# A change to a kernel

A Trainium2 kernel in raw Bass. Each change is traced through the code before it is run; then its result is given, and at the end why.

## The inputs

From the reference program:

~~~python
kernel_name = 'mk_adj_ffn_d1_adj_r2_56a2d4'
~~~

The reference program's inputs, by name, type and shape:

~~~text
x: float32 [8, 1024, 128]
adj: float32 [8, 1024, 1024]
nodemask: float32 [8, 1024]
L0_gnn_weight: float32 [5, 128, 128]
L0_gnn_w_ih: float32 [384, 128]
L0_gnn_w_hh: float32 [384, 128]
L0_gnn_b_ih: float32 [384]
L0_gnn_b_hh: float32 [384]
L0_ffn_Wr: float32 [128, 8]
L0_ffn_br: float32 [8]
L0_ffn_W1: float32 [8, 128, 256]
L0_ffn_b1: float32 [8, 256]
L0_ffn_W2: float32 [8, 256, 128]
L0_ffn_b2: float32 [8, 128]
L0_ffn_gamma: float32 [128]
L0_ffn_beta: float32 [128]
~~~

## The kernel

This version passes the check below. Parts that the changes do not touch are left out, as marked.

~~~python
from contextlib import ExitStack
import concourse.bass as bass
from concourse import mybir
ALU = mybir.AluOpType
ACT = mybir.ActivationFunctionType
F32 = mybir.dt.float32
F32R = mybir.dt.float32r
U8 = mybir.dt.uint8
U32 = mybir.dt.uint32
AX_X = mybir.AxisListType.X
P = 128
LN_EPS = 1e-5
TOP_K = 2
# ... lines 14 to 16 left out
def build_gnn_ffn(nc, x, adj, nodemask, gnn_w, w_ih, w_hh, b_ih, b_hh, Wr, br, W1, b1, W2, b2, gamma, beta, out):
    B, N, D = x.shape
    LAYERS = gnn_w.shape[0]
    E, _, F = W1.shape
    KB = N // P
    HW = N // 2
    HK = KB // 2
    G = 3 * D
    PAIRS = B // 2
# ... lines 26 to 29 left out
    FB = F // P
    UNITS = 2 * TOP_K * FB
    CAPACITY = float(-(-B * N * 5 // (4 * E)))
    assert D == P and HW == 512 and CHUNKS == SLOTS * (LAYERS - 1) and FB == 2 and UNITS == 8 and PAIRS >= 2
    wc_dram = nc.dram_tensor("wc_dram", [LAYERS, P, 2 * G], F32, kind="Internal").ap()
    x1_dram = nc.dram_tensor("x1_dram", [B, N, D], F32, kind="Internal").ap()
    z_dram = nc.dram_tensor("z_dram", [B, N, D], F32, kind="Internal").ap()
    def batch(t, b):
        return t.rearrange("b (k p) d -> b p k d", p=P)[b]
    adj_rows = adj.rearrange("b i j -> (b i) j")
    with ExitStack() as whole:
        def alloc_in(stack, space):
            return lambda name, shape, dt=F32: stack.enter_context(space(name, shape, dt))
        def sem_in(stack):
            return lambda name: stack.enter_context(nc.semaphore(name))
        sb = alloc_in(whole, nc.sbuf_tensor)
        sem = sem_in(whole)
# ... lines 47 to 52 stand in the diff
            eng.sem_inc(waits_passed, 1)
        def token_stats(dve, blocks, src, stat6, mv, step_sem, step, done_sem):
            if not (isinstance(step, int) and step == 1):
                dve.wait_ge(done_sem, step - 1)
            for k in range(blocks):
                ins = nc.vector.bn_stats(stat6[:, k, :], src[:, k, :])
            ins.then_inc(step_sem, 1)
            dve.wait_ge(step_sem, step)
            detach(dve)
            for k in range(blocks):
                ins = nc.vector.bn_aggr(mv[:, k, :], stat6[:, k, :])
            ins.then_inc(done_sem, 1)
        def inverse_deviation(pool, mv, rstd, stats_sem, stats_count, step_sem, step, done_sem):
            pool.wait_ge(stats_sem, stats_count)
            detach(pool)
            blocks = mv.shape[1]
            nc.gpsimd.tensor_scalar(rstd[:, 0:blocks], mv[:, :, 1], LN_EPS, None, ALU.add).then_inc(step_sem, 1)
            pool.wait_ge(step_sem, step)
            nc.gpsimd.tensor_tensor(rstd[:, 0:blocks], rstd[:, 0:blocks], neg_half[:, 0:blocks], ALU.pow).then_inc(done_sem, 1)
# ... lines 72 to 83 left out
        with ExitStack() as phase1:
            sb = alloc_in(phase1, nc.sbuf_tensor)
            sem = sem_in(phase1)
# ... lines 87 to 91 left out
            hT = [sb(f"hT{n}", [P, N]) for n in range(2)]
            hT_hi = [sb(f"hT_hi{n}", [P, N], F32R) for n in range(2)]
            hT_lo = [sb(f"hT_lo{n}", [P, N], F32R) for n in range(2)]
            nat_hi = [sb(f"nat_hi{n}", [P, KB, D], F32R) for n in range(2)]
# ... lines 96 to 103 stand in the diff
            gate_z = [sb(f"gate_z{h}", [P, HW]) for h in range(2)]
# ... lines 105 to 111 stand in the diff
            rstd_first = sb("rstd_first", [P, KB])
            a_first = [exact(a_next[:, 4 * r:4 * r + 4, :]).rearrange("p c n -> p (c n)") for r in range(4)] + [a_raw[:, r] for r in range(2)]
# ... lines 114 to 118 left out
            stats_step, stats_done, norm_step = sem("stats_step"), sem("stats_done"), sem("norm_step")
            ln1_done = [sem(f"ln1_done{n}") for n in range(2)]
            xbuf_loaded = [sem(f"xbuf_loaded{n}") for n in range(2)]
            def compare_first(c):
                nc.vector.tensor_scalar(a_mat[c // KB][:, c % KB, :], a_first[c % 6], 0.0, None, ALU.not_equal).then_inc(a_compared, 1)
            with ExitStack() as stage0:
# ... lines 125 to 139 left out
                def _(sp):
                    sp.dma_start(w_ih_nat[:], w_ih.rearrange("(g p) d -> p g d", p=P)).then_inc(w_loaded, 16)
                    sp.dma_start(w_hh_nat[:], w_hh.rearrange("(g p) d -> p g d", p=P)).then_inc(w_loaded, 16)
                    sp.dma_start(w_nat[:], gnn_w.rearrange("l d e -> d l e")).then_inc(w_loaded, 16)
                    for lane in range(2):
                        sp.dma_start(xn[lane][:], batch(x, lane)).then_inc(x_loaded[lane], 16)
                    for c in range(CHUNKS - 2):
                        if c >= 6:
                            sp.wait_ge(a_compared, c - 5)
                        sp.dma_start(a_first[c % 6], adj_rows[c * P:(c + 1) * P, :]).then_inc(first_loaded[c % 6], 16)
                @block.scalar
                def _(act):
                    act.dma_start(mask_nat[:], nodemask.rearrange("b (k p) -> (b k) p", p=P)).then_inc(mask_loaded, 16)
                    with nc.allow_non_contiguous_dma(reason="384 bias values, one per partition"):
                        act.dma_start(bias_ih[:], b_ih.rearrange("(g p) -> p g", p=P)).then_inc(bias_loaded, 16)
                        act.dma_start(bias_hh[:], b_hh.rearrange("(g p) -> p g", p=P)).then_inc(bias_loaded, 16)
                    act.wait_ge(transposed, 2)
                    nc.scalar.activation(w_hhT[:, 0:G], ps_hh[:], ACT.Copy).then_inc(hi_done, 1)
                    for n in range(LAYERS):
                        act.wait_ge(wc_done, n + 1)
                        nc.scalar.activation(wc_split[n][:, 0:G], ps_wc[n % 2][:], ACT.Copy).then_inc(hi_done, 1)
                        act.wait_ge(wc_lo_done, n + 1)
                        if n == 0:
                            nc.scalar.activation(w_cur[1][:], w_cur[0][:], ACT.Copy).then_inc(w_cur_loaded[1], 16)
                            act.sem_inc(w_cur_loaded[0], 16)
                        act.dma_start(wc_dram[n], exact(wc_split[n])).then_inc(wc_stored, 16)
                @block.gpsimd
# ... lines 167 to 176 stand in the diff
                @block.tensor
                def _(pe):
# ... lines 179 to 230 left out
            with ExitStack() as stage1:
                ps1, sem = alloc_in(stage1, nc.psum_tensor), sem_in(stage1)
                ps_agg = [ps1(f"ps_agg{h}", [P, HW]) for h in range(2)]
# ... lines 234 to 244 left out
                hT_hi_done = [sem(f"hT_hi_done{n}") for n in range(2)]
# ... lines 246 to 251 stand in the diff
                def hblocks(h):
                    return slice(h * HK, (h + 1) * HK)
# ... lines 254 to 258 left out
                def _(sp):
# ... lines 260 to 292 left out
                            weights(1, 0, S_PAIR * (p + 1))
# ... lines 294 to 306 stand in the diff
                        pool.dma_start(batch(x1_dram, b), xbuf[lane][:]).then_inc(x1z_stored, 16)
                        norm_apply(pool, KB, xbuf[lane], z_nat, mv2[lane], rstd, stats_done, number + 1,
# ... lines 309 to 311 left out
                        pool.dma_start(batch(z_dram, b), z_nat[:]).then_inc(x1z_stored, 16)
                        nc.gpsimd.tensor_tensor(z_fold[:], z_nat[:, 0:HK, :], z_nat[:, HK:KB, :], ALU.add).then_inc(fold_step, 1)
                        pool.wait_ge(fold_step, 3 * b + 1)
                        nc.gpsimd.tensor_tensor(z_fold[:, 0:2, :], z_fold[:, 0:2, :], z_fold[:, 2:4, :], ALU.add).then_inc(fold_step, 1)
                        pool.wait_ge(fold_step, 3 * b + 2)
# ... lines 317 to 324 stand in the diff
                    with pool.Fori(0, PAIRS - 1) as p:
                        for lane in range(2):
                            number = 4 * p + 2 + lane
                            norm_apply(pool, KB, xn[lane], xn[lane], mv1[lane], rstd, stats_done, number + 1,
# ... lines 329 to 337 stand in the diff
                        for k in range(HK):
                            tr = nc.tensor.transpose(ps_t[h][:, k * P:(k + 1) * P], xn[lane][:, h * HK + k, :], ident[:])
# ... lines 340 to 386 left out
                    def slot(p, l, q, edge="", last=False):
# ... lines 388 to 391 left out
                        def turn_result():
# ... lines 393 to 401 left out
                            if edge == "tail" and q == 3:
                                if last:
                                    pe.wait_ge(x1_done, 4 * p + 1)
# ... lines 405 to 411 stand in the diff
                            pe.wait_ge(ln1_done[1], p + 1)
# ... lines 413 to 419 left out
                        if edge == "tail" and q >= 2 and not last:
                            pe.wait_ge(x1_done, 4 * p - 1 + q)
# ... lines 422 to 444 left out
                    with pe.Fori(0, PAIRS - 1) as p:
                        pair(p, False)
# ... lines 447 to 454 stand in the diff
                        nc.scalar.activation(nat_hi[lane][:, hblocks(h), :], xn[lane][:, hblocks(h), :],
# ... lines 456 to 526 left out
                def _(dve):
# ... lines 528 to 530 left out
                    def new_x_features(lane, h, n):
                        dve.wait_ge(hT_hi_done[lane], 2 * n + 2)
                        nc.vector.tensor_tensor(hT_lo[lane][:, half(h)], ps_t[h][:], exact(hT_hi[lane][:, half(h)]),
                                                ALU.subtract).then_inc(hT_ready[lane], 1)
                    def final_state(p, lane, h):
                        if h == 0:
                            dve.wait_ge(xbuf_loaded[lane], 16 * p + 16)
                            detach(dve)
                        for k in range(HK):
                            x_block = xbuf[lane][:, h * HK + k, :]
                            ins = nc.vector.scalar_tensor_tensor(x_block, ps_t[h][:, k * P:(k + 1) * P],
# ... lines 542 to 547 stand in the diff
                        lane, h = q // 2, q % 2
                        before_lane, before_h = before(q)
                        at_start = isinstance(p, int) and p == 0 and edge == "head"
                        if not (edge == "tail" and q == 3 and last):
# ... lines 552 to 557 stand in the diff
                        dve.wait_ge(in_mm, s + 1)
                        dve.wait_ge(cand_done, s + 1)
                        nc.vector.tensor_tensor(cand[h][:], ps_in[:], cand[h][:], ALU.add).then_inc(pre_done, 1)
# ... lines 561 to 579 left out
                        if edge == "tail" and not last:
                            dve.wait_ge(agg_done, 4 * t + 2 * lane + 2)
                            nc.vector.tensor_copy(a_mat[lane][:, 4 * h + 2:4 * h + 4, :],
                                                  a_next[:, KB * lane + 4 * h + 2:KB * lane + 4 * h + 4, :]).then_inc(a_dve[lane], 1)
# ... lines 584 to 593 stand in the diff
                            dve.wait_ge(x1_done, 4 * p)
                            token_stats(dve, KB, xbuf[1], stat6, mv2[1], stats_step, 4 * p + 2, stats_done)
                        dve.wait_ge(n_act, s + 1)
                        nc.vector.tensor_tensor(diff[:], hT[lane][:, half(h)], cand[h][:], ALU.subtract).then_inc(diff_done, 1)
                        dve.wait_ge(z_act, s + 1)
                        dve.wait_ge(diff_done, s + 1)
                        nc.vector.tensor_tensor(gate_z[h][:], gate_z[h][:], diff[:], ALU.mult).then_inc(zd_done, 1)
                        dve.wait_ge(zd_done, s + 1)
                        nc.vector.tensor_tensor(hT[lane][:, half(h)], cand[h][:], gate_z[h][:], ALU.add).then_inc(h_done, 1)
# ... lines 603 to 624 left out
                    for c in range(KB, CHUNKS):
# ... lines 626 to 629 left out
                        if c == KB + 3:
                            dve.wait_ge(agg_hi_done, 1)
                            nc.vector.tensor_tensor(agg_lo[0][:], ps_agg[0][:], exact(agg_hi[0][:]), ALU.subtract).then_inc(agg_split, 1)
# ... lines 633 to 637 left out
                    with dve.Fori(0, PAIRS - 1) as p:
                        pair(p, False)
# ... lines 640 to 649 stand in the diff
            w_raw = [sb(f"w_raw{i}", [P, TOP_K, 2 * F]) for i in range(2)]
            w_hi = [sb(f"w_hi{i}", [P, TOP_K, 2 * F], F32R) for i in range(2)]
            w_lo = [sb(f"w_lo{i}", [P, TOP_K, 2 * F], F32R) for i in range(2)]
            z_in = [sb(f"z_in{i}", [P, KB, D]) for i in range(2)]
            z_res = [sb(f"z_res{i}", [P, KB, D]) for i in range(2)]
            x_res = [sb(f"x_res{i}", [P, KB, D]) for i in range(2)]
# ... lines 656 to 664 left out
            b1_sel = sb("b1_sel", [P, FB, C])
            b2_mix = sb("b2_mix", [P, B])
            top_w_all = sb("top_w_all", [P, C])
            gamma_all, beta_all = sb("gamma_all", [P, D]), sb("beta_all", [P, D])
            expert_row = sb("expert_row", [1, C], U32)
# ... lines 670 to 803 stand in the diff
            w_raw_loaded = [sem(f"w_raw_loaded{i}") for i in range(2)]
# ... lines 805 to 808 left out
            y_mm, y_copied, yt_done, res_added, res_step, res_stats = (
# ... lines 810 to 815 stand in the diff
            def following(bt):
# ... lines 817 to 825 left out
            def hblocks(h):
                return slice(h * HK, (h + 1) * HK)
# ... lines 828 to 841 left out
            def _(sp):
# ... lines 843 to 849 left out
                def refill(bt):
# ... lines 851 to 856 left out
                    sp.dma_start(z_in[parity][:], batch(z_dram, number(bt) + 2)).then_inc(z_in_loaded[parity], 16)
                def store(bt, h):
                    sp.wait_ge(out_step, 4 * (2 * number(bt) + h) + 4)
                    sp.dma_start(batch(out, number(bt))[:, hblocks(h), :], res[h][:]).then_inc(out_stored[h], 16)
                def residuals(bt):
# ... lines 862 to 873 stand in the diff
                        refill((i + 1, parity))
# ... lines 875 to 885 left out
            def _(pool):
                def split_first_weights(bt):
                    parity = bt[1]
                    for k in range(TOP_K):
                        pool.wait_ge(w_hi_done, 2 * number(bt) + k + 1)
                        nc.gpsimd.tensor_tensor(w_lo[parity][:, k, 0:F], w_raw[parity][:, k, 0:F], exact(w_hi[parity][:, k, 0:F]),
                                                ALU.subtract).then_inc(w1_split, 1)
                def finish(bt, h):
# ... lines 894 to 897 left out
                    inverse_deviation(pool, mvb[h], rstdb[h], res_stats, n + 1, out_step, 4 * n + 1, rstd_done)
                    pool.wait_ge(x_res_loaded[parity], 16 * i + 16)
                    nc.gpsimd.tensor_tensor(x_half, x_half, beta_all[:].unsqueeze(1).to_broadcast(shape), ALU.add).then_inc(out_step, 1)
                    pool.wait_ge(out_normed, n + 1)
# ... lines 902 to 907 stand in the diff
                    for parity in range(2):
# ... lines 909 to 915 left out
            def _(pe):
# ... lines 917 to 943 left out
                def second_product(bt, u):
# ... lines 945 to 951 left out
                    mm = nc.tensor.matmul(ps_y[h][:], w_l, g_hi[u % 4][:], start=False, stop=(u % 4 == 3))
                    if u % 4 == 3:
                        mm.then_inc(y_mm, 1)
                def step(bt, u, last):
                    if not (last and u + 3 >= UNITS):
                        first_product(*ahead(bt, u, 3))
                    second_product(bt, u)
                    if u == 1 and not is_first(bt):
                        features_to_tokens(previous(bt), 1)
                    if u == 2 and not last:
                        tokens_to_features(following(bt), 0)
                    if u == 5:
# ... lines 964 to 970 stand in the diff
                first_product((0, 0), 2)
# ... lines 972 to 974 left out
            def _(act):
                def round_tokens(bt, h):
                    act.wait_ge(zt_done, 2 * number(bt) + h + 1)
                    nc.scalar.activation(zT_hi[:, half(h)], ps_zt[:], ACT.Copy).then_inc(zt_hi_done, 1)
                def copy_mixture(bt, h):
                    act.wait_ge(y_mm, 2 * number(bt) + h + 1)
                    detach(act)
                    nc.scalar.activation(yT[h][:], ps_y[h][:], ACT.Identity,
                                         bias=b2_mix[:, bass.ds(number(bt), 1)]).then_inc(y_copied, 1)
# ... lines 984 to 1002 left out
                def step(bt, u, last):
                    if not (last and u + 2 >= UNITS):
                        activate(*ahead(bt, u, 2))
                    if u == 0 and not is_first(bt):
                        copy_mixture(previous(bt), 1)
                    if u in (1, 2) and not last:
                        round_weights(following(bt), u - 1)
                    if u == 3 and not last:
                        round_tokens(following(bt), 0)
                    if u == 4:
# ... lines 1013 to 1021 stand in the diff
                steps(act, step)
                copy_mixture(LAST_BATCH, 1)
            @block.vector
            def _(dve):
                def split_tokens(bt, h):
                    dve.wait_ge(zt_hi_done, 2 * number(bt) + h + 1)
                    nc.vector.tensor_tensor(zT_lo[:, half(h)], ps_zt[:], exact(zT_hi[:, half(h)]), ALU.subtract).then_inc(zt_split, 1)
# ... lines 1029 to 1056 left out
                def step(bt, u, last):
# ... lines 1058 to 1067 left out
                    if u == 3 and not last:
                        split_tokens(following(bt), 0)
                    if u == 6:
# ... lines 1071 to 1079 stand in the diff
                steps(dve, step)
                apply_norm(LAST_BATCH, 0)
# ... lines 1082 to 1099 left out
~~~

## The check

Each version is built for the chip and then run in the instruction-level simulator with its race detector on. The run must end, and the outputs must be finite and agree with the reference within bounds. A version can fail by a data race, a semaphore race, a deadlock, NaN or inf, wrong values, a read of memory that it has not written, or a refusal by the build. The simulator fills memory that was never written with NaN and refuses most reads of bytes that still belong to an earlier tile.

## Change 1, to the kernel above

~~~diff
--- before.py
+++ after.py
@@ -47,6 +47,18 @@
         ident = sb("ident", [P, P])
         zsum = sb("zsum", [P, B, D])
         neg_half = sb("neg_half", [P, KB])
+        ones, minus_ones = sb("ones", [P, P]), sb("minus_ones", [P, P])
+        iota_e = sb("iota_e", [B, E])
+        xbuf = [sb(f"xbuf{n}", [P, KB, D]) for n in range(2)]
+        xn = [sb(f"xn{n}", [P, KB, D]) for n in range(2)]
+        mv2 = [sb(f"mv2_{n}", [P, KB, 2]) for n in range(2)]
+        rstd_last = [sb(f"rstd_last{n}", [P, KB]) for n in range(2)]
+        mean_rstd = [sb(f"mean_rstd{n}", [P, KB]) for n in range(2)]
+        sumT = sb("sumT", [P, B])
+        Wr_sb, br_row = sb("Wr_sb", [P, E]), sb("br_row", [1, E])
+        b1_sb, b2_sb = sb("b1_sb", [E, F]), sb("b2_sb", [E, D])
+        gb_row = sb("gb_row", [1, 2, D])
+        params_loaded, wr_scaled = sem("params_loaded"), sem("wr_scaled")
         ident_zero, ident_ready, consts_ready = sem("ident_zero"), sem("ident_ready"), sem("consts_ready")
         waits_passed = sem("waits_passed")
         def detach(eng):
@@ -96,8 +108,6 @@
             nat_lo = [sb(f"nat_lo{n}", [P, KB, D], F32R) for n in range(2)]
             agg_hi = [sb(f"agg_hi{h}", [P, HW], F32R) for h in range(2)]
             agg_lo = [sb(f"agg_lo{h}", [P, HW], F32R) for h in range(2)]
-            xbuf = [sb(f"xbuf{n}", [P, KB, D]) for n in range(2)]
-            xn = [sb(f"xn{n}", [P, KB, D]) for n in range(2)]
             z_nat = sb("z_nat", [P, KB, D])
             z_fold = sb("z_fold", [P, HK, D])
             cand = [sb(f"cand{h}", [P, HW]) for h in range(2)]
@@ -105,7 +115,6 @@
             diff = sb("diff", [P, HW])
             stat6 = sb("stat6", [P, KB, 6])
             mv1 = [sb(f"mv1_{n}", [P, KB, 2]) for n in range(2)]
-            mv2 = [sb(f"mv2_{n}", [P, KB, 2]) for n in range(2)]
             rstd = sb("rstd", [P, KB])
             bias_ih, bias_hh, bias_rz = sb("bias_ih", [P, 3]), sb("bias_hh", [P, 3]), sb("bias_rz", [P, 2])
             mask_tok = sb("mask_tok", [P, B * KB])
@@ -167,10 +176,14 @@
                 def _(pool):
                     nc.gpsimd.memset(ident[:], 0.0).then_inc(ident_zero, 1)
                     nc.gpsimd.memset(neg_half[:], -0.5).then_inc(consts_ready, 1)
+                    nc.gpsimd.memset(ones[:], 1.0).then_inc(consts_ready, 1)
+                    nc.gpsimd.memset(minus_ones[:], -1.0).then_inc(consts_ready, 1)
+                    nc.gpsimd.iota(iota_e[:], pattern=[[1, E]], base=0, channel_multiplier=0,
+                                   allow_small_or_imprecise_dtypes=True).then_inc(consts_ready, 1)
                     pool.wait_ge(ident_zero, 1)
                     nc.gpsimd.affine_select(out=ident[:], in_=ident[:], compare_op=ALU.not_equal, fill=1.0, base=0,
                                             pattern=[[-1, P]], channel_multiplier=1).then_inc(ident_ready, 1)
-                    pool.wait_ge(consts_ready, 1)
+                    pool.wait_ge(consts_ready, 4)
                     inverse_deviation(pool, mv1[0], rstd_first, stats_done, 1, norm_step, 1, norm_step)
                     norm_apply(pool, KB, xn[1], xn[1], mv1[1], rstd, stats_done, 2, norm_step, 3, ln1_done[1])
                     pool.wait_ge(ln1_done[1], 1)
@@ -246,6 +259,8 @@
                 hT_ready = [sem(f"hT_ready{n}") for n in range(2)]
                 x1_done, ln2_done, fold_step = sem("x1_done"), sem("ln2_done"), sem("fold_step")
                 x1z_stored = sem("x1z_stored")
+                last_stat_step, last_stats, last_step = sem("last_stat_step"), sem("last_stats"), sem("last_step")
+                sums_done, sums_copied, x_last_stored = sem("sums_done"), sem("sums_copied"), sem("x_last_stored")
                 block = stage1.enter_context(nc.Block())
                 def half(h):
                     return slice(h * HW, (h + 1) * HW)
@@ -294,13 +309,21 @@
                     for c in range(CHUNKS - 2, CHUNKS):
                         sp.wait_ge(a_compared, c - 5)
                         sp.dma_start(a_first[c % 6], adj_rows[c * P:(c + 1) * P, :]).then_inc(first_loaded[c % 6], 16)
+                    for dst, src in ((Wr_sb[:], Wr), (br_row[:], br.rearrange("(o e) -> o e", o=1)), (b1_sb[:], b1), (b2_sb[:], b2),
+                                     (gb_row[:, 0, :], gamma.rearrange("(o d) -> o d", o=1)),
+                                     (gb_row[:, 1, :], beta.rearrange("(o d) -> o d", o=1))):
+                        sp.dma_start(dst, src).then_inc(params_loaded, 16)
                     sp.wait_ge(wc_stored, 16 * LAYERS)
                     with sp.Fori(0, PAIRS - 1) as p:
                         pair(p, False)
                     pair(PAIRS - 1, True)
+                    for lane in range(2):
+                        sp.wait_ge(x1_done, 4 * (PAIRS - 1) + 2 * lane + 2)
+                        sp.dma_start(batch(x1_dram, B - 2 + lane), xbuf[lane][:]).then_inc(x_last_stored, 16)
+                    sp.wait_ge(x_last_stored, 32)
                 @block.gpsimd
                 def _(pool):
-                    def norm_out(p, lane, number, last):
+                    def norm_out(p, lane, number):
                         b = 2 * p + lane
                         pool.wait_ge(x1_done, 2 * b + 2)
                         detach(pool)
@@ -317,8 +340,7 @@
                         nc.gpsimd.tensor_tensor(zsum[:, b, :], z_fold[:, 0, :], z_fold[:, 1, :], ALU.add).then_inc(fold_step, 1)
                         pool.wait_ge(x1z_stored, 32 * b + 32)
                         pool.wait_ge(fold_step, 3 * b + 3)
-                        if not last:
-                            pool.dma_start(xbuf[lane][:], batch(x, b + 2)).then_inc(xbuf_loaded[lane], 16)
+                        pool.dma_start(xbuf[lane][:], batch(x, b + 2)).then_inc(xbuf_loaded[lane], 16)
                     pool.wait_ge(first_loaded[(CHUNKS - 1) % 6], 16 * ((CHUNKS - 1) // 6 + 1))
                     for lane in range(2):
                         pool.dma_start(xbuf[lane][:], batch(x, lane)).then_inc(xbuf_loaded[lane], 16)
@@ -329,9 +351,16 @@
                                        norm_step, 2 * number + 1, ln1_done[lane])
                             pool.wait_ge(ln1_done[lane], p + 2)
                         for lane in range(2):
-                            norm_out(p, lane, 4 * p + 4 + lane, False)
-                    for lane in range(2):
-                        norm_out(PAIRS - 1, lane, 4 * PAIRS - 2 + lane, True)
+                            norm_out(p, lane, 4 * p + 4 + lane)
+                    pool.wait_ge(params_loaded, 96)
+                    nc.gpsimd.tensor_scalar(Wr_sb[:], Wr_sb[:], 1.0 / N, None, ALU.mult).then_inc(wr_scaled, 1)
+                    for n in range(4):
+                        lane, h = n // 2, n % 2
+                        inverse_deviation(pool, mv2[lane][:, hblocks(h), :], rstd_last[lane][:, hblocks(h)], last_stats, n + 1,
+                                          last_step, 3 * n + 1, last_step)
+                        pool.wait_ge(last_step, 3 * n + 2)
+                        nc.gpsimd.tensor_tensor(mean_rstd[lane][:, hblocks(h)], mv2[lane][:, hblocks(h), 0],
+                                                rstd_last[lane][:, hblocks(h)], ALU.mult).then_inc(last_step, 1)
                 @block.tensor
                 def _(pe):
                     def x_to_features(lane, h):
@@ -405,7 +434,11 @@
                                 else:
                                     pe.wait_ge(hT_ready[0], 2 * t + 3)
                             state_to_tokens(s, q)
-                        gates(s, t, q, very_first, turn_result)
+                        if last and edge == "tail" and q == 3:
+                            gates(s, t, q, False, lambda: None)
+                            turn_result()
+                        else:
+                            gates(s, t, q, very_first, turn_result)
                         if edge == "head" and q < 2:
                             if not (isinstance(p, int) and p == 0):
                                 pe.wait_ge(x1_done, 4 * p - 1 + q)
@@ -447,8 +480,24 @@
                         slot(p + 1, 0, 0, "head")
                         slot(p + 1, 0, 1, "head")
                     pair(PAIRS - 1, True)
+                    pe.wait_ge(fold_step, 3 * (B - 2))
+                    pe.wait_ge(consts_ready, 4)
+                    for b in range(B - 2):
+                        mm = nc.tensor.matmul(ps_agg[1][:, b:b + 1], zsum[:, b, :], ones[:, 0:1], start=True, stop=True)
+                    mm.then_inc(sums_done, 1)
                     pe.wait_ge(x1_done, 4 * PAIRS - 2)
                     state_to_tokens(S_PAIR * PAIRS, 0)
+                    for lane in range(2):
+                        col = B * lane
+                        for k in range(KB):
+                            if k % HK == 0:
+                                pe.wait_ge(last_step, 3 * (2 * lane + k // HK) + 3)
+                            nc.tensor.matmul(ps_agg[0][:, col:col + 1], xbuf[lane][:, k, :], rstd_last[lane][:, k:k + 1],
+                                             start=(k == 0), stop=(k == KB - 1))
+                        for h in range(2):
+                            mm = nc.tensor.matmul(ps_agg[0][:, col + 1:col + 1 + HK], minus_ones[:], mean_rstd[lane][:, hblocks(h)],
+                                                  start=(h == 0), stop=(h == 1))
+                        mm.then_inc(sums_done, 1)
                 @block.scalar
                 def _(act):
                     def new_x_tokens(lane, h):
@@ -542,6 +591,11 @@
                                                                  mask_tok[:, bass.ds((2 * p + lane) * KB + h * HK + k, 1)],
                                                                  x_block, ALU.mult, ALU.add)
                         ins.then_inc(x1_done, 1)
+                    def half_stats(n):
+                        lane, h = n // 2, n % 2
+                        dve.wait_ge(x1_done, 4 * (PAIRS - 1) + n + 1)
+                        token_stats(dve, HK, xbuf[lane][:, hblocks(h), :], stat6, mv2[lane][:, hblocks(h), :],
+                                    last_stat_step, n + 1, last_stats)
                     def slot(p, l, q, edge="", last=False):
                         t = LAYERS * p + l
                         s = SLOTS * t + q
@@ -552,6 +606,9 @@
                             dve.wait_ge(agg_hi_done, s + 2)
                             nc.vector.tensor_tensor(agg_lo[1 - h][:], ps_agg[1 - h][:], exact(agg_hi[1 - h][:]),
                                                     ALU.subtract).then_inc(agg_split, 1)
+                        if edge == "tail" and q == 2 and last:
+                            dve.wait_ge(stats_done, 4 * PAIRS - 2)
+                            half_stats(0)
                         dve.wait_ge(r_act, s + 1)
                         dve.wait_ge(hn_mm, s + 1)
                         nc.vector.scalar_tensor_tensor(cand[h][:], ps_hn[:], bias_hh[:, 2:3], cand[h][:], ALU.add, ALU.mult).then_inc(cand_done, 1)
@@ -584,10 +641,9 @@
                         if edge == "" and isinstance(l, int) and not last:
                             dve.wait_ge(xn_loaded[h], 16 * p + 16)
                             token_stats(dve, KB, xn[h], stat6, mv1[h], stats_step, 4 * p + 3 + h, stats_done)
-                        if edge == "tail" and q == 3:
-                            number = 4 * p + (2 if last else 4)
+                        if edge == "tail" and q == 3 and not last:
                             dve.wait_ge(x1_done, 4 * p + 2)
-                            token_stats(dve, KB, xbuf[0], stat6, mv2[0], stats_step, number + 1, stats_done)
+                            token_stats(dve, KB, xbuf[0], stat6, mv2[0], stats_step, 4 * p + 5, stats_done)
                         if edge == "head" and q == 1 and not at_start:
                             for n in range(2):
                                 dve.wait_ge(a_act[n], 2 * p)
@@ -640,10 +696,16 @@
                         slot(p + 1, 0, 0, "head")
                         slot(p + 1, 0, 1, "head")
                     pair(PAIRS - 1, True)
+                    half_stats(1)
+                    half_stats(2)
                     dve.wait_ge(trans_done, S_PAIR * PAIRS)
                     final_state(PAIRS - 1, 1, 1)
-                    dve.wait_ge(x1_done, 4 * PAIRS)
-                    token_stats(dve, KB, xbuf[1], stat6, mv2[1], stats_step, 4 * PAIRS, stats_done)
+                    half_stats(3)
+                    dve.wait_ge(sums_done, 1)
+                    nc.vector.tensor_copy(sumT[:, 0:B - 2], ps_agg[1][:, 0:B - 2]).then_inc(sums_copied, 1)
+                    dve.wait_ge(sums_done, 3)
+                    nc.vector.tensor_reduce(sumT[:, B - 2:B], ps_agg[0][:, 0:2 * B].rearrange("p (l c) -> p l c", c=B)[:, :, 0:HK + 1],
+                                            AX_X, ALU.add).then_inc(sums_copied, 1)
         with ExitStack() as phase2:
             sb, ps, sem = alloc_in(phase2, nc.sbuf_tensor), alloc_in(phase2, nc.psum_tensor), sem_in(phase2)
             C = B * TOP_K
@@ -670,134 +732,17 @@
             z_in_loaded = [sem(f"z_in_loaded{i}") for i in range(2)]
             z_res_loaded = [sem(f"z_res_loaded{i}") for i in range(2)]
             x_res_loaded = [sem(f"x_res_loaded{i}") for i in range(2)]
-            row_loaded = sem("row_loaded")
-            with ExitStack() as routing:
-                sbr, psr, semr = alloc_in(routing, nc.sbuf_tensor), alloc_in(routing, nc.psum_tensor), sem_in(routing)
-                Wr_sb, br_row = sbr("Wr_sb", [P, E]), sbr("br_row", [1, E])
-                b1_sb, b2_sb = sbr("b1_sb", [E, F]), sbr("b2_sb", [E, D])
-                gb_row = sbr("gb_row", [1, 2, D])
-                ones = sbr("ones", [E, P])
-                mean_w = sbr("mean_w", [P, 1])
-                meanT = sbr("meanT", [P, B])
-                iota_e = sbr("iota_e", [B, E])
-                logits, rw, rw2, e2 = (sbr(n, [B, E]) for n in ("logits", "rw", "rw2", "e2"))
-                peak, total, inv_total = sbr("peak", [B, 4]), sbr("total", [B, 4]), sbr("inv_total", [B, 4])
-                load, over, quot = (sbr(n, [B, E]) for n in ("load", "over", "quot"))
-                top, top_i, top_f = sbr("top", [B, 8]), sbr("top_i", [B, 8], U32), sbr("top_f", [B, 8])
-                onehot, w_dense = sbr("onehot", [B, TOP_K, E]), sbr("w_dense", [B, E])
-                top_e, top_w = sbr("top_e", [B, TOP_K]), sbr("top_w", [B, TOP_K])
-                w_diag = sbr("w_diag", [B, TOP_K, B])
-                oh_T, wd_T = sbr("oh_T", [E, C]), sbr("wd_T", [E, B])
-                ps_mean, ps_small = psr("ps_mean", [P, B]), psr("ps_small", [P, 512])
-                ps_load, ps_t8 = psr("ps_load", [P, 512]), psr("ps_t8", [P, 512])
-                ps_sel, ps_bc = psr("ps_sel", [P, 512]), psr("ps_bc", [P, 512])
-                params_loaded = semr("params_loaded")
-                pe_step, act_step, dve_step, pool_step = (semr(n) for n in ("pe_step", "act_step", "dve_step", "pool_step"))
-                block = routing.enter_context(nc.Block())
-                @block.sync
-                def _(sp):
-                    for dst, src in ((Wr_sb[:], Wr), (br_row[:], br.rearrange("(o e) -> o e", o=1)), (b1_sb[:], b1), (b2_sb[:], b2),
-                                     (gb_row[:, 0, :], gamma.rearrange("(o d) -> o d", o=1)),
-                                     (gb_row[:, 1, :], beta.rearrange("(o d) -> o d", o=1))):
-                        sp.dma_start(dst, src).then_inc(params_loaded, 16)
-                    for i in range(2):
-                        sp.dma_start(z_in[i][:], batch(z_dram, i)).then_inc(z_in_loaded[i], 16)
-                    for i in range(2):
-                        sp.dma_start(z_res[i][:], batch(z_dram, i)).then_inc(z_res_loaded[i], 16)
-                        sp.dma_start(x_res[i][:], batch(x1_dram, i)).then_inc(x_res_loaded[i], 16)
-                    sp.wait_ge(dve_step, 17)
-                    for k in range(TOP_K):
-                        sp.dma_start(expert_row[:, k * B:(k + 1) * B].rearrange("o (b c) -> o b c", c=1),
-                                     top_i[:, k:k + 1]).then_inc(row_loaded, 16)
-                    sp.wait_ge(row_loaded, 16 * TOP_K)
-                @block.gpsimd
-                def _(pool):
-                    nc.gpsimd.memset(mean_w[:], 1.0 / N).then_inc(pool_step, 1)
-                    nc.gpsimd.memset(ones[:], 1.0).then_inc(pool_step, 1)
-                    nc.gpsimd.iota(iota_e[:], pattern=[[1, E]], base=0, channel_multiplier=0,
-                                   allow_small_or_imprecise_dtypes=True).then_inc(pool_step, 1)
-                @block.tensor
-                def _(pe):
-                    pe.wait_ge(pool_step, 3)
-                    for b in range(B):
-                        mm = nc.tensor.matmul(ps_mean[:, b:b + 1], zsum[:, b, :], mean_w[:], start=True, stop=True)
-                    mm.then_inc(pe_step, 1)
-                    pe.wait_ge(params_loaded, 96)
-                    nc.tensor.matmul(ps_bc[:, 256:384], ones[0:1, :], gb_row[:, 0, :], start=True, stop=True)
-                    nc.tensor.matmul(ps_bc[:, 384:512], ones[0:1, :], gb_row[:, 1, :], start=True, stop=True).then_inc(pe_step, 1)
-                    pe.wait_ge(dve_step, 1)
-                    nc.tensor.matmul(ps_small[0:B, 0:E], meanT[:], Wr_sb[:], start=True, stop=False)
-                    nc.tensor.matmul(ps_small[0:B, 0:E], ones[0:1, 0:B], br_row[:], start=False, stop=True).then_inc(pe_step, 1)
-                    pe.wait_ge(dve_step, 5)
-                    nc.tensor.matmul(ps_load[0:B, 0:E], ones[:, 0:B], rw[:], start=True, stop=True).then_inc(pe_step, 1)
-                    pe.wait_ge(dve_step, 25)
-                    for k in range(TOP_K):
-                        nc.tensor.transpose(ps_t8[0:E, k * B:(k + 1) * B], onehot[:, k, :], ident[0:B, 0:B])
-                    nc.tensor.transpose(ps_t8[0:E, C:C + B], w_dense[:], ident[0:B, 0:B]).then_inc(pe_step, 1)
-                    pe.wait_ge(dve_step, 27)
-                    for f in range(FB):
-                        nc.tensor.matmul(ps_sel[:, f * C:(f + 1) * C], b1_sb[:, f * P:(f + 1) * P], oh_T[:], start=True, stop=True)
-                    nc.tensor.matmul(ps_sel[:, FB * C:FB * C + B], b2_sb[:], wd_T[:], start=True, stop=True)
-                    nc.tensor.matmul(ps_bc[:, 0:C], ones[:], w_diag[:].rearrange("b k c -> b (k c)"), start=True,
-                                     stop=True).then_inc(pe_step, 1)
-                @block.scalar
-                def _(act):
-                    act.wait_ge(dve_step, 3)
-                    nc.scalar.activation(rw[:], logits[:], ACT.Exp, bias=peak[:, 0:1], accum_out=total[:, 0:1]).then_inc(act_step, 1)
-                    act.wait_ge(dve_step, 13)
-                    nc.scalar.activation(e2[:], rw2[:], ACT.Exp, bias=peak[:, 1:2], accum_out=total[:, 1:2]).then_inc(act_step, 1)
-                    act.wait_ge(dve_step, 18)
-                    nc.scalar.activation(top_e[:], top[:, 0:TOP_K], ACT.Exp, bias=peak[:, 2:3], accum_out=total[:, 2:3]).then_inc(act_step, 1)
-                @block.vector
-                def _(dve):
-                    def step(ins, n):
-                        ins.then_inc(dve_step, 1)
-                        dve.wait_ge(dve_step, n)
-                    dve.wait_ge(pe_step, 1)
-                    step(nc.vector.tensor_copy(meanT[:], ps_mean[:]), 1)
-                    dve.wait_ge(pe_step, 3)
-                    step(nc.vector.tensor_copy(logits[:], ps_small[0:B, 0:E]), 2)
-                    step(nc.vector.tensor_reduce(peak[:, 0:1], logits[:], AX_X, ALU.max, negate=True), 3)
-                    dve.wait_ge(act_step, 1)
-                    step(nc.vector.reciprocal(inv_total[:, 0:1], total[:, 0:1]), 4)
-                    step(nc.vector.tensor_scalar(rw[:], rw[:], inv_total[:, 0:1], None, ALU.mult), 5)
-                    dve.wait_ge(pe_step, 4)
-                    step(nc.vector.tensor_scalar(load[:], ps_load[0:B, 0:E], float(N), CAPACITY, ALU.mult, ALU.max), 6)
-                    step(nc.vector.reciprocal(quot[:], load[:]), 7)
-                    step(nc.vector.tensor_scalar(over[:], load[:], CAPACITY, None, ALU.is_gt), 8)
-                    step(nc.vector.scalar_tensor_tensor(quot[:], quot[:], CAPACITY, over[:], ALU.mult, ALU.mult), 9)
-                    step(nc.vector.tensor_scalar(over[:], over[:], -1.0, 1.0, ALU.mult, ALU.add), 10)
-                    step(nc.vector.tensor_tensor(quot[:], quot[:], over[:], ALU.add), 11)
-                    step(nc.vector.tensor_tensor(rw2[:], rw[:], quot[:], ALU.mult), 12)
-                    step(nc.vector.tensor_reduce(peak[:, 1:2], rw2[:], AX_X, ALU.max, negate=True), 13)
-                    dve.wait_ge(act_step, 2)
-                    step(nc.vector.reciprocal(inv_total[:, 1:2], total[:, 1:2]), 14)
-                    step(nc.vector.tensor_scalar(rw2[:], e2[:], inv_total[:, 1:2], None, ALU.mult), 15)
-                    step(nc.vector.max(top[:], rw2[:]), 16)
-                    step(nc.vector.max_index(top_i[:], top[:], rw2[:]), 17)
-                    step(nc.vector.tensor_scalar(peak[:, 2:3], top[:, 0:1], -1.0, None, ALU.mult), 18)
-                    step(nc.vector.tensor_copy(top_f[:], top_i[:]), 19)
-                    dve.wait_ge(act_step, 3)
-                    step(nc.vector.reciprocal(inv_total[:, 2:3], total[:, 2:3]), 20)
-                    step(nc.vector.tensor_scalar(top_w[:], top_e[:], inv_total[:, 2:3], None, ALU.mult), 21)
-                    dve.wait_ge(pool_step, 3)
-                    for k in range(TOP_K):
-                        ins = nc.vector.tensor_scalar(onehot[:, k, :], iota_e[:], top_f[:, k:k + 1], None, ALU.is_equal)
-                    step(ins, 22)
-                    for k in range(TOP_K):
-                        ins = nc.vector.tensor_scalar(w_diag[:, k, :], ident[0:B, 0:B], top_w[:, k:k + 1], None, ALU.mult)
-                    step(ins, 23)
-                    step(nc.vector.tensor_scalar(w_dense[:], onehot[:, 0, :], top_w[:, 0:1], None, ALU.mult), 24)
-                    step(nc.vector.scalar_tensor_tensor(w_dense[:], onehot[:, 1, :], top_w[:, 1:2], w_dense[:], ALU.mult, ALU.add), 25)
-                    dve.wait_ge(pe_step, 5)
-                    step(nc.vector.tensor_copy(oh_T[:], ps_t8[0:E, 0:C]), 26)
-                    step(nc.vector.tensor_copy(wd_T[:], ps_t8[0:E, C:C + B]), 27)
-                    dve.wait_ge(pe_step, 6)
-                    nc.vector.tensor_copy(b1_sel[:].rearrange("p f c -> p (f c)"), ps_sel[:, 0:FB * C])
-                    nc.vector.tensor_copy(b2_mix[:], ps_sel[:, FB * C:FB * C + B])
-                    nc.vector.tensor_copy(top_w_all[:], ps_bc[:, 0:C])
-                    nc.vector.tensor_copy(gamma_all[:], ps_bc[:, 256:384])
-                    step(nc.vector.tensor_copy(beta_all[:], ps_bc[:, 384:512]), 28)
+            logit_max, total, inv_total = (sb(n, [B, 3]) for n in ("logit_max", "total", "inv_total"))
+            rw, rw2, e2, quot = (sb(n, [B, E]) for n in ("rw", "rw2", "e2", "quot"))
+            top, top_i, top_f = sb("top", [B, 8]), sb("top_i", [B, 8], U32), sb("top_f", [B, 8])
+            onehot, w_dense = sb("onehot", [B, TOP_K, E]), sb("w_dense", [B, E])
+            top_e, top_w = sb("top_e", [B, TOP_K]), sb("top_w", [B, TOP_K])
+            w_diag = sb("w_diag", [B, TOP_K, B])
+            oh_T, wd_T = sb("oh_T", [E, C]), sb("wd_T", [E, B])
+            warm = sb("warm", [1, 1])
+            pe_step, act_step, dve_step = (sem(n) for n in ("pe_step", "act_step", "dve_step"))
+            z_last_done = [sem(f"z_last_done{n}") for n in range(2)]
+            z_last_stored = sem("z_last_stored")
             ps_l1 = [ps(f"ps_l1_{i}", [P, HW]) for i in range(4)]
             ps_y = [ps(f"ps_y{h}", [P, HW]) for h in range(2)]
             ps_zt, ps_yt = ps("ps_zt", [P, HW]), ps("ps_yt", [P, HW])
@@ -810,6 +755,8 @@
                 sem(n) for n in ("y_mm", "y_copied", "yt_done", "res_added", "res_step", "res_stats"))
             out_step, rstd_done, out_normed = sem("out_step"), sem("rstd_done"), sem("out_normed")
             out_stored = [sem(f"out_stored{h}") for h in range(2)]
+            ps_logits, ps_load, ps_rows, ps_t8 = (ps_l1[i] for i in range(4))
+            ps_sel, ps_bc = ps_y
             block = phase2.enter_context(nc.Block())
             def number(bt):
                 return 2 * bt[0] + bt[1]
@@ -862,12 +809,22 @@
                     parity = bt[1]
                     sp.dma_start(z_res[parity][:], batch(z_dram, number(bt) + 2)).then_inc(z_res_loaded[parity], 16)
                     sp.dma_start(x_res[parity][:], batch(x1_dram, number(bt) + 2)).then_inc(x_res_loaded[parity], 16)
+                for i in range(2):
+                    sp.dma_start(z_in[i][:], batch(z_dram, i)).then_inc(z_in_loaded[i], 16)
+                for i in range(2):
+                    sp.dma_start(z_res[i][:], batch(z_dram, i)).then_inc(z_res_loaded[i], 16)
+                    sp.dma_start(x_res[i][:], batch(x1_dram, i)).then_inc(x_res_loaded[i], 16)
                 for h in range(2):
                     sp.sem_inc(out_stored[h], 16)
+                sp.wait_ge(dve_step, 14)
                 gather((0, 0))
                 gather((0, 1))
+                for n in (1, 0):
+                    sp.wait_ge(z_last_done[n], 1)
+                    sp.dma_start(batch(z_dram, B - 2 + n), xn[n][:]).then_inc(z_last_stored, 16)
                 refill((0, 0))
                 refill((0, 1))
+                sp.wait_ge(z_last_stored, 32)
                 with sp.Fori(0, B // 2 - 2) as i:
                     for parity in range(2):
                         store((i, parity), 0)
@@ -902,6 +859,10 @@
                     nc.gpsimd.tensor_tensor(res[h][:], res[h][:], gamma_all[:].unsqueeze(1).to_broadcast(shape), ALU.mult).then_inc(out_step, 1)
                     pool.wait_ge(out_step, 4 * n + 3)
                     nc.gpsimd.tensor_tensor(res[h][:], res[h][:], x_half, ALU.add).then_inc(out_step, 1)
+                for k in range(KB):
+                    ins = nc.gpsimd.tensor_scalar(xn[0][:, k, :], xbuf[0][:, k, :], mv2[0][:, k, 0:1], rstd_last[0][:, k:k + 1],
+                                                  ALU.subtract, ALU.mult)
+                ins.then_inc(z_last_done[0], 1)
                 split_first_weights((0, 0))
                 split_first_weights((0, 1))
                 with pool.Fori(0, B // 2 - 1) as i:
@@ -964,7 +925,28 @@
                         features_to_tokens(bt, 0)
                     if u == 6 and not last:
                         tokens_to_features(following(bt), 1)
+                pe.wait_ge(wr_scaled, 1)
+                nc.tensor.matmul(ps_logits[0:B, 0:E], sumT[:], Wr_sb[:], start=True, stop=False)
+                nc.tensor.matmul(ps_logits[0:B, 0:E], ones[0:1, 0:B], br_row[:], start=False, stop=True).then_inc(pe_step, 1)
+                nc.tensor.matmul(ps_bc[:, 256:384], ones[0:1, :], gb_row[:, 0, :], start=True, stop=True)
+                nc.tensor.matmul(ps_bc[:, 384:512], ones[0:1, :], gb_row[:, 1, :], start=True, stop=True).then_inc(pe_step, 1)
+                pe.wait_ge(dve_step, 3)
+                nc.tensor.matmul(ps_load[0:B, 0:E], ones[0:B, 0:B], rw[:], start=True, stop=True).then_inc(pe_step, 1)
                 tokens_to_features((0, 0), 0)
+                pe.wait_ge(dve_step, 12)
+                for k in range(TOP_K):
+                    mm = nc.tensor.matmul(ps_rows[0:1, k * B:(k + 1) * B], top_f[:, k:k + 1], ident[0:B, 0:B], start=True, stop=True)
+                mm.then_inc(pe_step, 1)
+                pe.wait_ge(dve_step, 20)
+                for k in range(TOP_K):
+                    nc.tensor.transpose(ps_t8[0:E, k * B:(k + 1) * B], onehot[:, k, :], ident[0:B, 0:B])
+                nc.tensor.transpose(ps_t8[0:E, C:C + B], w_dense[:], ident[0:B, 0:B]).then_inc(pe_step, 1)
+                nc.tensor.matmul(ps_bc[:, 0:C], ones[0:B, :], w_diag[:].rearrange("b k c -> b (k c)"), start=True, stop=True)
+                pe.wait_ge(dve_step, 22)
+                for f in range(FB):
+                    nc.tensor.matmul(ps_sel[:, f * C:(f + 1) * C], b1_sb[:, f * P:(f + 1) * P], oh_T[:], start=True, stop=True)
+                nc.tensor.matmul(ps_sel[:, FB * C:FB * C + B], b2_sb[:], wd_T[:], start=True, stop=True).then_inc(pe_step, 1)
+                pe.wait_ge(dve_step, 23)
                 first_product((0, 0), 0)
                 first_product((0, 0), 1)
                 tokens_to_features((0, 0), 1)
@@ -1013,9 +995,18 @@
                         copy_mixture(bt, 0)
                     if u == 7 and not last:
                         round_tokens(following(bt), 1)
+                act.wait_ge(dve_step, 1)
+                nc.scalar.activation(rw[:], ps_logits[0:B, 0:E], ACT.Exp, bias=logit_max[:, 0:1],
+                                     accum_out=total[:, 0:1]).then_inc(act_step, 1)
+                round_tokens((0, 0), 0)
+                act.wait_ge(dve_step, 7)
+                nc.scalar.activation(e2[:], rw2[:], ACT.Exp, bias=logit_max[:, 1:2], accum_out=total[:, 1:2]).then_inc(act_step, 1)
+                act.wait_ge(dve_step, 13)
+                nc.scalar.activation(top_e[:], top[:, 0:TOP_K], ACT.Exp, bias=logit_max[:, 2:3], accum_out=total[:, 2:3]).then_inc(act_step, 1)
+                nc.scalar.activation(warm[:], ones[0:1, 0:1], ACT.Gelu).then_inc(act_step, 1)
+                act.wait_ge(dve_step, 23)
                 for k in range(TOP_K):
                     round_weights((0, 0), k)
-                round_tokens((0, 0), 0)
                 activate((0, 0), 0)
                 round_tokens((0, 0), 1)
                 activate((0, 0), 1)
@@ -1071,9 +1062,60 @@
                         add_residual(bt, 0)
                     if u == 7 and not last:
                         split_tokens(following(bt), 1)
+                def step_done(ins, n):
+                    ins.then_inc(dve_step, 1)
+                    dve.wait_ge(dve_step, n)
+                def last_z(blocks):
+                    for k in blocks:
+                        ins = nc.vector.tensor_scalar(xn[1][:, k, :], xbuf[1][:, k, :], mv2[1][:, k, 0:1], rstd_last[1][:, k:k + 1],
+                                                      ALU.subtract, ALU.mult)
+                    return ins
+                dve.wait_ge(pe_step, 1)
+                step_done(nc.vector.tensor_reduce(logit_max[:, 0:1], ps_logits[0:B, 0:E], AX_X, ALU.max, negate=True), 1)
+                last_z(range(0, 2))
+                dve.wait_ge(act_step, 1)
+                step_done(nc.vector.reciprocal(inv_total[:, 0:1], total[:, 0:1]), 2)
+                step_done(nc.vector.tensor_scalar(rw[:], rw[:], inv_total[:, 0:1], None, ALU.mult), 3)
+                last_z(range(2, 3))
+                dve.wait_ge(pe_step, 3)
+                step_done(nc.vector.reciprocal(quot[:], ps_load[0:B, 0:E]), 4)
+                step_done(nc.vector.tensor_scalar(quot[:], quot[:], CAPACITY / N, 1.0, ALU.mult, ALU.min), 5)
+                step_done(nc.vector.tensor_tensor(rw2[:], rw[:], quot[:], ALU.mult), 6)
+                step_done(nc.vector.tensor_reduce(logit_max[:, 1:2], rw2[:], AX_X, ALU.max, negate=True), 7)
+                split_tokens((0, 0), 0)
+                dve.wait_ge(act_step, 2)
+                step_done(nc.vector.reciprocal(inv_total[:, 1:2], total[:, 1:2]), 8)
+                step_done(nc.vector.tensor_scalar(rw2[:], e2[:], inv_total[:, 1:2], None, ALU.mult), 9)
+                step_done(nc.vector.max(top[:], rw2[:]), 10)
+                step_done(nc.vector.max_index(top_i[:], top[:], rw2[:]), 11)
+                step_done(nc.vector.tensor_copy(top_f[:], top_i[:]), 12)
+                step_done(nc.vector.tensor_scalar(logit_max[:, 2:3], top[:, 0:1], -1.0, None, ALU.mult), 13)
+                dve.wait_ge(pe_step, 4)
+                step_done(nc.vector.tensor_copy(expert_row[:], ps_rows[0:1, 0:C]), 14)
+                dve.wait_ge(act_step, 3)
+                step_done(nc.vector.reciprocal(inv_total[:, 2:3], total[:, 2:3]), 15)
+                step_done(nc.vector.tensor_scalar(top_w[:], top_e[:], inv_total[:, 2:3], None, ALU.mult), 16)
+                for k in range(TOP_K):
+                    ins = nc.vector.tensor_scalar(onehot[:, k, :], iota_e[:], top_f[:, k:k + 1], None, ALU.is_equal)
+                step_done(ins, 17)
+                for k in range(TOP_K):
+                    ins = nc.vector.tensor_scalar(w_diag[:, k, :], ident[0:B, 0:B], top_w[:, k:k + 1], None, ALU.mult)
+                step_done(ins, 18)
+                step_done(nc.vector.tensor_scalar(w_dense[:], onehot[:, 0, :], top_w[:, 0:1], None, ALU.mult), 19)
+                step_done(nc.vector.scalar_tensor_tensor(w_dense[:], onehot[:, 1, :], top_w[:, 1:2], w_dense[:], ALU.mult, ALU.add), 20)
+                last_z(range(3, 5))
+                dve.wait_ge(pe_step, 5)
+                step_done(nc.vector.tensor_copy(oh_T[:], ps_t8[0:E, 0:C]), 21)
+                step_done(nc.vector.tensor_copy(wd_T[:], ps_t8[0:E, C:C + B]), 22)
+                last_z(range(5, KB)).then_inc(z_last_done[1], 1)
+                dve.wait_ge(pe_step, 6)
+                nc.vector.tensor_copy(b1_sel[:].rearrange("p f c -> p (f c)"), ps_sel[:, 0:FB * C])
+                nc.vector.tensor_copy(b2_mix[:], ps_sel[:, FB * C:FB * C + B])
+                nc.vector.tensor_copy(top_w_all[:], ps_bc[:, 0:C])
+                nc.vector.tensor_copy(gamma_all[:], ps_bc[:, 256:384])
+                step_done(nc.vector.tensor_copy(beta_all[:], ps_bc[:, 384:512]), 23)
                 for k in range(TOP_K):
                     split_second_weights((0, 0), k)
-                split_tokens((0, 0), 0)
                 split_activations((0, 0), 0)
                 split_tokens((0, 0), 1)
                 split_activations((0, 0), 1)
~~~

### Trace

1. Hunks in order.
- 47: allocates `ones`, `minus_ones`, `iota_e`, `xbuf`, `xn`, `mv2`, `rstd_last`, `mean_rstd`, `sumT` and the parameters for the whole kernel; adds `params_loaded`, `wr_scaled`.
- 96, 105: remove the phase-1 allocations of `xbuf`, `xn`, `mv2`.
- 167: Pool writes the constants; `consts_ready` wait becomes 4.
- 246: six new stage-1 semaphores.
- 294: SP loads parameters and stores the last two `xbuf`; `norm_out` loses `last`.
- 317, 329: last-pair `norm_out` removed; Pool scales `Wr_sb`, computes `rstd_last`, `mean_rstd`.
- 405: PE reorders `gates` and `turn_result` in the last slot.
- 447: PE sums into `ps_agg[1]` and `ps_agg[0]`.
- 542 to 640: `half_stats` on `stat6`, `mv2`; DVE evacuates into `sumT`.
- 670, 810: routing block removed; its PSUM aliases `ps_l1` and `ps_y`.
- 862 to 1071: routing spread over the phase-2 engines; last `z` goes through `xn`.

2. Space. New persistent bytes per partition: `xbuf` and `xn` 4 × 4096, about 4 KiB of constants. In phase 1 only the constants are growth. Phase 2 grows by about 20 KiB. Its printed buffers are `w_*` 6 × 4096 and `z_in`, `z_res`, `x_res` 6 × 4096, far from the limit. Phase 1's total cannot be formed, since lines 87 to 91 are left out; with two `a_mat`, `a_next` and `a_raw` it may be tight. PSUM in phase 2 is 4 + 2 + 2 = 8 banks, unchanged.

3. `consts_ready`: `neg_half`, `ones`, `minus_ones`, `iota` give 4, and both waits ask for 4, the full count.

4. `token_stats` for `half_stats(n)`: step n+1 on fresh semaphores. For n = 0 the step is the integer 1 and the first wait is skipped. Is `stat6` still being read by the previous `bn_aggr`? `dve.wait_ge(stats_done, 4 * PAIRS - 2)` precedes it. Count: 2 in stage 0, then 4p+3, 4p+4, 4p+5 and the head's 4(p+1)+2 per trip; the last trip p = PAIRS-2 ends at 4·PAIRS-2. It matches. For n = 1..3, `wait_ge(last_stats, n)` orders `stat6` reuse.

5. Is `mv2` overwritten while Pool's `norm_out` of pair PAIRS-2 still reads it? `half_stats(0)` waits `x1_done` ≥ 4(PAIRS-1)+1, produced by `final_state(PAIRS-1, 0, 0)`, which waits `xbuf_loaded[0]` ≥ 16·PAIRS. That DMA is issued by Pool after `x1z_stored` ≥ 32b+32, so after the `z_nat` store that followed `norm_apply`. Lane 1 closes the same way through `xbuf_loaded[1]`.

6. Can `half_stats(0)` deadlock at tail q = 2? It needs `final_state(last, 0, 0)` issued earlier on DVE. The passing code waits `x1_done` ≥ 4p+2 in tail q = 3, and after the pair only `final_state(PAIRS-1, 1, 1)` remains. So (1,0) lies in q = 3, (0,1) in q = 2, (0,0) in q = 1. This inference fits; lines 561 to 579 are left out. `half_stats(1)` and `(2)` after the pair need 4p+2 and 4p+3, both issued by then.

7. Pool's `last_step`: per n, 3n+1 from the add, 3n+2 from the pow, 3n+3 from the product. PE waits 3, 6, 9, 12 for (lane, h) = (0,0) to (1,1). `state_to_tokens` precedes those waits on PE, so `trans_done` is reached, `final_state(1,1)` and `half_stats(3)` run, and 12 arrives.

8. `ps_agg[1]`: the sums are written after `pair(PAIRS - 1, True)`. The last readers of `ps_agg[1]` are the hi copy and the `agg_lo` subtract for slot q = 3, whose `agg_split` the q = 3 gates presumably consume first (left out). `fold_step` reaches 3(B-2) at b = B-3, the last `norm_out`. DVE copies after `sums_done` ≥ 1 while PE writes only `ps_agg[0]`, another bank.

9. `ps_agg[0]` groups. With B = 8: lane 0 uses column 0 (eight matmuls) and columns 1..4, lane 1 column 8 and 9..12. Each group finishes before the next `start=True`. The Trainium skill, PSUM — Partial Sum Buffer, states that a first matmul clears bits and not data, so finished columns survive. Values: column 0 is Σ x·rstd per feature; columns 1..4 hold −Σ mean·rstd over both halves. The reduce over `0:HK + 1` gives Σ z. `Wr_sb` carries 1/N. `sums_done` totals 1 + 2 = 3.

10. Reordering at 405: `turn_result` now follows the gates and waits `x1_done` ≥ 4p+1, met at q = 1. It writes `ps_t` for slot q = 2, read by `final_state(1,0)`. The bodies are left out; the printed lines show no cycle.

11. Block boundary. `sumT`, `mv2`, `rstd_last`, `iota_e`, `zsum` and the stored `z_dram` are read in phase 2 with no wait on `sums_copied`. The passing code crossed blocks likewise for `zsum`; the Trainium skill does not say what a block end guarantees. DMAs are drained explicitly: `x_last_stored` ≥ 32, `x1z_stored` by Pool, `params_loaded` ≥ 96 by Pool, with `wr_scaled` chaining to PE.

12. `pe_step`: logits 1, `ps_bc` 2, load 3, rows 4, `ps_t8` 5, select 6. `act_step`: 1, 2, 3, warm 4. ACT reads `ps_logits` after `dve_step` ≥ 1, so DVE's reduce has finished on that bank. `ps_load`, `ps_rows`, `ps_t8` are separate banks. `ps_bc[:, 0:C]` with `start=True` leaves columns 256..511 intact, and is read after `pe_step` ≥ 6; the Trainium skill, TensorE: Matmul & The Clock Gate, states matmuls complete in program order. `first_product` waits `dve_step` ≥ 23, which follows `act_step` ≥ 3, so all aliased banks are free.

13. Cycle around `ps_zt`: PE issues `tokens_to_features((0, 0), 0)` after `pe_step` 3; ACT's `round_tokens` follows Exp 1; DVE's `split_tokens` follows step 7 and waits `zt_hi_done` ≥ 1. None depends on a later step. `z_in` loads are SP's first instructions.

14. Values. `min(CAPACITY/(N·load), 1)` equals the old clamp. `expert_row` is a float-to-uint32 copy of exact small integers, column k·B+b, the old layout. `gather` follows `dve_step` ≥ 14.

15. `rw`: DVE rewrites it after `act_step` ≥ 1. `total[:, 1:2]`, `[:, 2:3]` are distinct columns. `last_z` writes distinct `xn[1]` blocks; its increment sits on the last instruction, the pattern `final_state` uses. Pool writes `xn[0]` with SBUF operands only.

16. `z_dram` batches B-2, B-1: stored after `z_last_done`. `refill((0, ·))` reads batches 2, 3; with B = 8 these differ from 6, 7, and `z_last_stored` ≥ 32 precedes the loop. `b1_sel` reaches ACT through `dve_step` ≥ 23; `gamma_all` reaches Pool through `out_normed` from later DVE work.

17. Weighing. No printed line yields a certain fault. Open risks: phase-1 SBUF, the unseen `gates` waits, and the four unincremented copies before step 23. The riskiest new access is `first_product` writing `ps_l1` over the routing banks, closed by `pe.wait_ge(dve_step, 23)`. The version is expected to pass.

Verdict before the run: it passes the check (chance of passing: 62 in 100).

### Result

The version passed the check.

## Why change 1 passed

A near version failed with a data race:

~~~text
PsumBankConflict: PSUM bank conflict (core 0): DVE READ(ps_agg0) and the earlier PE WRITE(ps_agg0) both use PSUM bank 0, partitions 0-31, and nothing orders them: the earlier instruction is PE instruction #3141 and engine DVE is only synchronized with PE instructions through #3127.
Prior Instruction I-2121 :  PE Matmult out=[dt.float32@ps_agg0_set+16:[[512, 128], [1, 1]]] in=[dt.float32@rstd_last1_set+3:[[8, 128], [1, 1]], dt.float32@xbuf1_set+384:[[1024, 128], [1, 128]]] start_tensor_calc=False stop_tensor_calc=False tile_size=(128, 128) tile_position=(0, 0) 
[cut]
~~~

From that version to this one:

~~~diff
--- before.py
+++ after.py
@@ -481,21 +481,20 @@
                         slot(p + 1, 0, 1, "head")
                     pair(PAIRS - 1, True)
-                    ps_sums = ps_agg[0]
                     pe.wait_ge(fold_step, 3 * (B - 2))
                     pe.wait_ge(consts_ready, 4)
                     for b in range(B - 2):
-                        mm = nc.tensor.matmul(ps_sums[:, b:b + 1], zsum[:, b, :], ones[:, 0:1], start=True, stop=True)
+                        mm = nc.tensor.matmul(ps_agg[1][:, b:b + 1], zsum[:, b, :], ones[:, 0:1], start=True, stop=True)
                     mm.then_inc(sums_done, 1)
                     pe.wait_ge(x1_done, 4 * PAIRS - 2)
                     state_to_tokens(S_PAIR * PAIRS, 0)
                     for lane in range(2):
-                        col = B * (lane + 1)
+                        col = B * lane
                         for k in range(KB):
                             if k % HK == 0:
                                 pe.wait_ge(last_step, 3 * (2 * lane + k // HK) + 3)
-                            nc.tensor.matmul(ps_sums[:, col:col + 1], xbuf[lane][:, k, :], rstd_last[lane][:, k:k + 1],
+                            nc.tensor.matmul(ps_agg[0][:, col:col + 1], xbuf[lane][:, k, :], rstd_last[lane][:, k:k + 1],
                                              start=(k == 0), stop=(k == KB - 1))
                         for h in range(2):
-                            mm = nc.tensor.matmul(ps_sums[:, col + 1:col + 1 + HK], minus_ones[:], mean_rstd[lane][:, hblocks(h)],
+                            mm = nc.tensor.matmul(ps_agg[0][:, col + 1:col + 1 + HK], minus_ones[:], mean_rstd[lane][:, hblocks(h)],
                                                   start=(h == 0), stop=(h == 1))
                         mm.then_inc(sums_done, 1)
@@ -704,7 +703,7 @@
                     half_stats(3)
                     dve.wait_ge(sums_done, 1)
-                    nc.vector.tensor_copy(sumT[:, 0:B - 2], ps_agg[0][:, 0:B - 2]).then_inc(sums_copied, 1)
+                    nc.vector.tensor_copy(sumT[:, 0:B - 2], ps_agg[1][:, 0:B - 2]).then_inc(sums_copied, 1)
                     dve.wait_ge(sums_done, 3)
-                    nc.vector.tensor_reduce(sumT[:, B - 2:B], ps_agg[0][:, B:3 * B].rearrange("p (l c) -> p l c", c=B)[:, :, 0:HK + 1],
+                    nc.vector.tensor_reduce(sumT[:, B - 2:B], ps_agg[0][:, 0:2 * B].rearrange("p (l c) -> p l c", c=B)[:, :, 0:HK + 1],
                                             AX_X, ALU.add).then_inc(sums_copied, 1)
         with ExitStack() as phase2:
~~~

The tightest place is the hand-over of the batch sums from TensorE to VectorE at the end of stage 1. DVE copies the first B-2 sums after `dve.wait_ge(sums_done, 1)` only. PE goes on after that increment and issues the last two lanes' matmuls. It holds because the `zsum` matmuls write `ps_agg[1][:, b:b + 1]` and the copy reads `ps_agg[1]`, while the lane sums go to `ps_agg[0]`, read only after `dve.wait_ge(sums_done, 3)`.

The near version set `ps_sums = ps_agg[0]` for both groups. The message names a DVE read of `ps_agg0` and PE matmul I-2121, with inputs `rstd_last1` and `xbuf1` and output offset 16. That is lane 1's `col = B * (lane + 1)`, which gives B = 8. The read is the `tensor_copy` of columns 0..5, which waits for `sums_done` ≥ 1 and for none of the lane matmuls; the `tensor_reduce` waits for `sums_done` ≥ 3, which follows all of them. The columns are disjoint, but the bank is the same.

The deciding rule comes from the Trainium skill, PSUM — Partial Sum Buffer, and the message agrees. Two engines on one bank and quadrant at once collide even at different addresses, and readers can get wrong data. PSUM is therefore guarded by bank, not by column. Neither version was run on a chip.

The trace in hindsight. Step 11 is false in one item: it lists `zsum` among the tensors read in phase 2, but the change moves its only printed reader, the `ps_agg[1]` matmuls, into stage 1, behind `pe.wait_ge(fold_step, 3 * (B - 2))`. Step 8 decided it: "DVE copies after `sums_done` ≥ 1 while PE writes only `ps_agg[0]`, another bank". Step 17 named `first_product` as the riskiest access instead.

Steps 6, 8, 10 and 16 rested on left-out lines: the placement of `final_state`, the waits in `gates`, `turn_result`, and `out_normed`. Step 11 closed on the passing code's precedent. Steps 9 and 16 assumed B = 8, which offset 16 in the message confirms.

The result settles the phase-1 SBUF doubt, since the build accepted it. The block boundary, the unseen waits and the four unincremented copies raised no race in the simulator; on a chip they are not run.

To carry over. When a change packs several matmul results into a reused PSUM tile and evacuates them at different semaphore counts, check which bank TensorE may still be writing at each read; disjoint columns in one bank and quadrant do not separate the two engines.
